# Attention pipeline rescheduled: projection, V, row-max and normalisation steps moved, unit numbering derived from the schedule, split waits moved into the max tiles

A Trainium2 kernel in raw Bass, reviewed for correctness before it was run.

## The reference

~~~python
import numpy as np
import jax
import jax.numpy as jnp
def _softmax(x, axis=-1):
    return jax.nn.softmax(x, axis=axis)
def _gelu(x):
    return jax.nn.gelu(x, approximate=True)
def _silu(x):
    return jax.nn.silu(x)
def _sigmoid(x):
    return jax.nn.sigmoid(x)
def _layernorm(x, axis=-1, eps=1e-05):
    m = jnp.mean(x, axis=axis, keepdims=True)
    v = jnp.var(x, axis=axis, keepdims=True)
    return (x - m) / jnp.sqrt(v + eps)
def _scatter_add(tgt, idx, src, axis=0):
    return tgt.at[idx].add(src)
def _segment_sum(src, seg, n):
    return jax.ops.segment_sum(src, seg, n)
kernel_name = 'mk_macaron_d1_jaxref_r8_30e8dd'
def setup_inputs(seed: int=0):
    np.random.seed(seed)
    _w = jnp.asarray
    def _L0_attn_setup():
        import jax, jax.numpy as jnp
        import numpy as np
        B, T, D = (4, 256, 128)
        NUM_HEADS, HEAD_DIM = (16, 64)
        ROPE_THETA = 10000.0
        def precompute_freqs_cis(dim, max_seq_len, theta=10000.0):
            inv_freq = 1.0 / theta ** (jnp.arange(0, dim, 2, dtype=jnp.float32) / dim)
            freqs = jnp.outer(jnp.arange(max_seq_len, dtype=jnp.float32), inv_freq)
            return (jnp.cos(freqs), jnp.sin(freqs))
        def apply_rotary_emb(x, cos, sin):
            c = cos[None, None, :, :]
            s = sin[None, None, :, :]
            x1, x2 = jnp.split(x.astype(jnp.float32), 2, axis=-1)
            return jnp.concatenate([x1 * c - x2 * s, x1 * s + x2 * c], axis=-1).astype(x.dtype)
        key = jax.random.key(seed)
        ks = jax.random.split(key, 5)
        scale = 1.0 / np.sqrt(D)
        return {'x': jax.random.normal(ks[0], (B, T, D), dtype=jnp.float32), 'wq': jax.random.normal(ks[1], (NUM_HEADS * HEAD_DIM, D), dtype=jnp.float32) * scale, 'wk': jax.random.normal(ks[2], (NUM_HEADS * HEAD_DIM, D), dtype=jnp.float32) * scale, 'wv': jax.random.normal(ks[3], (NUM_HEADS * HEAD_DIM, D), dtype=jnp.float32) * scale, 'wo': jax.random.normal(ks[4], (D, NUM_HEADS * HEAD_DIM), dtype=jnp.float32) * scale}
    _L0_attn_in = _L0_attn_setup()
    def _L0_ffn_setup():
        import jax, jax.numpy as jnp
        import numpy as np
        DIM = 128
        HIDDEN = 384
        SCALE = 1.0 / 127.0
        def _dequant(w_int, dtype):
            return w_int.astype(dtype) * jnp.asarray(SCALE, dtype)
        key = jax.random.key(seed)
        k_x, k_g, k_u, k_d = jax.random.split(key, 4)
        x = jax.random.normal(k_x, (4, 256, DIM), dtype=jnp.float32)
        w_gate = jax.random.randint(k_g, (HIDDEN, DIM), -127, 128, dtype=jnp.int32)
        w_up = jax.random.randint(k_u, (HIDDEN, DIM), -127, 128, dtype=jnp.int32)
        w_down = jax.random.randint(k_d, (DIM, HIDDEN), -127, 128, dtype=jnp.int32)
        return {'x': x, 'w_gate': w_gate, 'w_up': w_up, 'w_down': w_down}
    _L0_ffn_in = _L0_ffn_setup()
    _d = {'L0_attn_x': _L0_attn_in['x'], 'L0_attn_wq': _L0_attn_in['wq'], 'L0_attn_wk': _L0_attn_in['wk'], 'L0_attn_wv': _L0_attn_in['wv'], 'L0_attn_wo': _L0_attn_in['wo'], 'L0_ffn_w_gate': _L0_ffn_in['w_gate'], 'L0_ffn_w_up': _L0_ffn_in['w_up'], 'L0_ffn_w_down': _L0_ffn_in['w_down']}
    _x0 = _d['L0_attn_x']
    _d['L0_attn_x'] = jax.random.normal(jax.random.fold_in(jax.random.key(seed), 1), (4, 1024, 128), dtype=_x0.dtype)
    del _x0
    return _d
def reference(L0_attn_x, L0_attn_wq, L0_attn_wk, L0_attn_wv, L0_attn_wo, L0_ffn_w_gate, L0_ffn_w_up, L0_ffn_w_down):
    def _L0_attn_ref(x, wq, wk, wv, wo):
        import jax, jax.numpy as jnp
        import numpy as np
        B, T, D = (4, 256, 128)
        NUM_HEADS, HEAD_DIM = (16, 64)
        ROPE_THETA = 10000.0
        def precompute_freqs_cis(dim, max_seq_len, theta=10000.0):
            inv_freq = 1.0 / theta ** (jnp.arange(0, dim, 2, dtype=jnp.float32) / dim)
            freqs = jnp.outer(jnp.arange(max_seq_len, dtype=jnp.float32), inv_freq)
            return (jnp.cos(freqs), jnp.sin(freqs))
        def apply_rotary_emb(x, cos, sin):
            c = cos[None, None, :, :]
            s = sin[None, None, :, :]
            x1, x2 = jnp.split(x.astype(jnp.float32), 2, axis=-1)
            return jnp.concatenate([x1 * c - x2 * s, x1 * s + x2 * c], axis=-1).astype(x.dtype)
        batch, seq_len, _ = x.shape
        q = jnp.einsum('btd,od->bto', x, wq, preferred_element_type=jnp.float32)
        k = jnp.einsum('btd,od->bto', x, wk, preferred_element_type=jnp.float32)
        v = jnp.einsum('btd,od->bto', x, wv, preferred_element_type=jnp.float32)
        q = q.reshape(batch, seq_len, NUM_HEADS, HEAD_DIM).transpose(0, 2, 1, 3)
        k = k.reshape(batch, seq_len, NUM_HEADS, HEAD_DIM).transpose(0, 2, 1, 3)
        v = v.reshape(batch, seq_len, NUM_HEADS, HEAD_DIM).transpose(0, 2, 1, 3)
        cos, sin = precompute_freqs_cis(HEAD_DIM, seq_len, ROPE_THETA)
        q = apply_rotary_emb(q, cos, sin)
        k = apply_rotary_emb(k, cos, sin)
        scale = jnp.asarray(HEAD_DIM ** (-0.5), dtype=jnp.float32)
        scores = jnp.einsum('bhid,bhjd->bhij', q, k, preferred_element_type=jnp.float32) * scale
        causal = jnp.tril(jnp.ones((seq_len, seq_len), dtype=bool))
        scores = jnp.where(causal, scores, -jnp.inf)
        probs = jax.nn.softmax(scores, axis=-1).astype(x.dtype)
        out = jnp.einsum('bhij,bhjd->bhid', probs, v, preferred_element_type=jnp.float32).astype(x.dtype)
        out = out.transpose(0, 2, 1, 3).reshape(batch, seq_len, NUM_HEADS * HEAD_DIM)
        out = jnp.einsum('btd,od->bto', out, wo, preferred_element_type=jnp.float32)
        return out
    def _L0_ffn_ref(x, w_gate, w_up, w_down):
        import jax, jax.numpy as jnp
        import numpy as np
        DIM = 128
        HIDDEN = 384
        SCALE = 1.0 / 127.0
        def _dequant(w_int, dtype):
            return w_int.astype(dtype) * jnp.asarray(SCALE, dtype)
        wg = _dequant(w_gate, x.dtype)
        wu = _dequant(w_up, x.dtype)
        wd = _dequant(w_down, x.dtype)
        gate = jnp.einsum('bsd,hd->bsh', x, wg)
        up = jnp.einsum('bsd,hd->bsh', x, wu)
        h = jax.nn.silu(gate) * up
        return jnp.einsum('bsh,dh->bsd', h, wd)
    x = L0_attn_x
    x = x + 0.5 * _L0_ffn_ref(_layernorm(x, axis=-1), L0_ffn_w_gate, L0_ffn_w_up, L0_ffn_w_down)
    x = x + _L0_attn_ref(_layernorm(x, axis=-1), L0_attn_wq, L0_attn_wk, L0_attn_wv, L0_attn_wo)
    x = x + 0.5 * _L0_ffn_ref(_layernorm(x, axis=-1), L0_ffn_w_gate, L0_ffn_w_up, L0_ffn_w_down)
    return x
_drawn_inputs = setup_inputs
def setup_inputs(seed=0):
    import zlib
    import numpy as np
    out = dict(_drawn_inputs(seed))
    spreads = {}
    factors = {'L0_attn_wq': 8.0, 'L0_attn_wk': 8.0, 'L0_attn_wv': 8.0, 'L0_attn_wo': 8.0}
    for name, (base, spread) in spreads.items():
        noise = np.random.default_rng([zlib.crc32(name.encode()), seed]).standard_normal(out[name].shape)
        drawn = base * np.exp(spread * noise) if base else spread * noise
        out[name] = jnp.asarray(drawn.astype(out[name].dtype))
    for name, factor in factors.items():
        out[name] = (out[name] * factor).astype(out[name].dtype)
    return out
~~~

## The kernel before

This version passed the check below.

Parts that the change does not touch are left out, as marked.

~~~python
import concourse.bass as bass
from concourse import mybir
from contextlib import ExitStack
F32 = mybir.dt.float32
F32R = mybir.dt.float32r
BF16 = mybir.dt.bfloat16
INT32 = mybir.dt.int32
ACT = mybir.ActivationFunctionType
ALU = mybir.AluOpType
AX = mybir.AxisListType
BATCH, SEQ, DIM = 4, 1024, 128
HEADS, HEAD_DIM, HIDDEN = 16, 64, 384
TOKENS = BATCH * SEQ
ROPE_THETA = 10000.0
EPS = 1e-5
DEQUANT = 1.0 / 127.0
SCORE_SCALE = HEAD_DIM ** -0.5
P = 128
CHUNK = 512
N_CHUNKS = TOKENS // CHUNK
FF_TILES = HIDDEN // P
PAIRS = HEADS // 2
ALL_PAIRS = BATCH * PAIRS
BLOCKS = SEQ // P
HALF = HEAD_DIM // 2
MASKED = -1e30
EXP_AND_LN = "natural_log_exp_and_others"
def some(count):
    return not isinstance(count, int) or count > 0
def settle(engine):
    engine.nop(nofuse=True)
# ... lines 32 to 36 left out
def macaron_half(nc, tag, x, x_arrived, x_rest_arrived, weights, mean_of, eps_col, mem_a, mem_b, banks, xn_out, x_out, stored, prefetch):
    (gate_high, gate_low), (up_high, up_low), w_down = weights
    with ExitStack() as ctx:
        def sem(name):
            return ctx.enter_context(nc.semaphore(f"{tag}_{name}"))
        def sb(name, shape, dt=F32):
            return ctx.enter_context(nc.sbuf_tensor(f"{tag}_{name}", shape, dt))
# ... lines 44 to 59 left out
        K = FF_TILES
        PAIRS_OF_CHUNKS = N_CHUNKS // 2
        def cols(c):
            return bass.ds(c * CHUNK, CHUNK)
        def all_chunks(engine, chunk):
            for u in range(2):
# ... lines 66 to 71 left out
        with nc.Block() as block:
            @block.tensor
            def _(pe):
# ... lines 75 to 92 left out
                def product(out, high, low, u, k):
                    w = slice(k * P, (k + 1) * P)
                    nc.tensor.matmul(out, high[:, w], xn_high[u][:], start=True, stop=False)
                    nc.tensor.matmul(out, high[:, w], xn_low[u][:], start=False, stop=False)
                    return nc.tensor.matmul(out, low[:, w], xn_high[u][:], start=False, stop=True)
                def chunk(i, u, first, last):
                    c = 2 * i + u
                    def gate_up(k):
                        n, m = K * c + k, K * u + k
                        if k == 0:
                            pe.wait_ge(low_done, c + 1)
                        if not (first and m < 2):
                            pe.wait_ge(silu_done, n - 1)
                        product(gate[m % 2][:], gate_high, gate_low, u, k).then_inc(gate_full, 1)
                        if not (first and m < 2):
                            pe.wait_ge(hidden_done, n - 1)
                        product(up[m % 2][:], up_high, up_low, u, k).then_inc(up_full, 1)
                    def down_of(k):
                        n, m = K * c + k, K * u + k
                        pe.wait_ge(hidden_done, n + 1)
                        if k == 0 and not (first and u == 0):
                            pe.wait_ge(x_done, c)
                        nc.tensor.matmul(down[:], w_down[:, k, :], hidden[m % 2], start=(k == 0),
                                         stop=(k == K - 1)).then_inc(down_done, 1)
                    gate_up(0)
                    if not last:
                        if first and u == 0 and x_rest_arrived is not None:
                            pe.wait_ge(x_rest_arrived, 16)
                        if norm_b and not first:
                            pe.wait_ge(centred_b_done, c - 1)
                        mean_a(c + 2)
                    gate_up(1)
                    down_of(0)
                    if norm_b and not first:
                        variance_b(c - 2)
                    gate_up(2)
                    if not last:
                        variance_a(c + 2)
                    down_of(1)
                    if norm_b and not (first and u == 0):
                        mean_b(c - 1, N_CHUNKS if last else c + 3)
                    down_of(2)
                if x_arrived is not None:
# ... lines 136 to 145 left out
            def _(act):
# ... lines 147 to 163 left out
                def rstd_of_b(c):
# ... lines 165 to 169 left out
                    nc.scalar.activation(rstd_b[:], rstd_b[:], ACT.Exp, scale=-0.5).then_inc(rstd_b_done, 1)
                def chunk(i, u, first, last):
                    c = 2 * i + u
                    def silu_of(k):
                        n, m = K * c + k, K * u + k
                        act.wait_ge(gate_full, n + 1)
                        if not (first and m < 2):
                            act.wait_ge(hidden_done, n - 1)
                        nc.scalar.activation(silu[m % 2], gate[m % 2][:], ACT.Silu).then_inc(silu_done, 1)
# ... lines 179 to 185 left out
                    if not last:
                        rstd_of_a(c + 2)
                    if norm_b and not first:
                        rstd_of_b(c - 2)
                    if norm_b and not (first and u == 0):
                        square_of_b(c - 1, 1 - u)
                act.preload_act_table_set(EXP_AND_LN)
# ... lines 193 to 202 left out
            def _(dve):
                def centre_a(c):
# ... lines 205 to 207 left out
                    nc.vector.tensor_tensor(centred_a, x[:, cols(c)], mean[:], ALU.subtract).then_inc(centred_a_done, 1)
                def normalise_a(c, u, first):
                    dve.wait_ge(rstd_a_done, c + 1)
                    if some(c):
                        dve.wait_ge(low_done, c)
                    nc.vector.tensor_tensor(xn_a, centred_a, rstd_a[:], ALU.mult).then_inc(xn_a_done, 1)
                    dve.wait_ge(xn_a_done, c + 1)
                    if not first:
                        dve.wait_ge(up_full, K * (c - 1))
                    nc.vector.tensor_copy(xn_high[u][:], xn_a).then_inc(high_done, 1)
                    dve.wait_ge(high_done, c + 1)
                    nc.vector.tensor_tensor(xn_low[u][:], xn_a, xn_high[u][:].bitcast(F32), ALU.subtract).then_inc(low_done, 1)
                def centre_b(c, u):
# ... lines 221 to 223 left out
                    nc.vector.tensor_tensor(centred_b[u], x[:, cols(c)], mean[:], ALU.subtract).then_inc(centred_b_done, 1)
                def chunk(i, u, first, last):
                    c = 2 * i + u
                    def hidden_of(k):
                        n, m = K * c + k, K * u + k
                        dve.wait_ge(silu_done, n + 1)
                        dve.wait_ge(up_full, n + 1)
                        if not (first and m < 2):
                            dve.wait_ge(down_done, n - 1)
                        nc.vector.tensor_tensor(hidden[m % 2], silu[m % 2], up[m % 2][:], ALU.mult).then_inc(hidden_done, 1)
# ... lines 234 to 237 left out
                    hidden_of(2)
                    if norm_b and not (first and u == 0):
                        centre_b(c - 1, 1 - u)
                    dve.wait_ge(down_done, K * (c + 1))
# ... lines 242 to 266 left out
            def _(sp):
                def body(i):
                    for u in range(2):
                        c = 2 * i + u
                        if norm_b:
                            sp.wait_ge(xn_b_done, c + 1)
                            sp.dma_start(xn_out[:, cols(c)], xn_b[u]).then_inc(stored[u], 16)
                        else:
                            sp.wait_ge(x_done, c + 1)
                            sp.dma_start(x_out[:, cols(c)], x[:, cols(c)]).then_inc(stored[u], 16)
# ... lines 277 to 288 left out
def attention(nc, x, xn_dram, xn_stored, w_pairs, wo_pairs, xn_cur, w_cur, loaded, cos, sin, tables_arrived, constants,
# ... lines 290 to 292 left out
    with ctx:
        def sb(name, shape, dt=F32):
            return ctx.enter_context(nc.sbuf_tensor(name, shape, dt))
        def sem(name):
            return ctx.enter_context(nc.semaphore(name))
# ... lines 298 to 318 left out
        scores, out_bank = banks[0:2], banks[2:4]
        max_bank, proj_bank, norm_bank = banks[4:6], banks[6], banks[7]
        ahead_banks = banks[0:4]
        swapped_of, rotated_of = (swapped, inv_sum[:, 0, :]), (rotated, inv_sum[:, 1, :])
        t_cos_of, t_sin_of = (t_cos, head_out[:, 0, :]), (t_sin, head_out[:, 1, :])
        ones_done = sem("ones_done")
        wo_loaded = [sem(f"wo_loaded{u}") for u in range(2)]
        filled = [sem(f"filled{u}") for u in range(2)]
        v_copied = [sem(f"v_copied{u}") for u in range(2)]
        proj_full, proj_free = sem("proj_full"), sem("proj_free")
        swap_done, rope_done, add_done = sem("swap_done"), sem("rope_done"), sem("add_done")
        high_done, split_done = sem("high_done"), sem("split_done")
        max_full, max_free = sem("max_full"), sem("max_free")
        max_ready = sem("max_ready")
        scores_full, probs_done = sem("scores_full"), sem("probs_done")
        out_step, sum_step = sem("out_step"), sem("sum_step")
        norm_full, norm_free = sem("norm_full"), sem("norm_free")
        ln_sum_done, inv_done, head_done = sem("ln_sum_done"), sem("inv_done"), sem("head_done")
        STEPS = [(0, j) for j in (0, 1, 3, 2)] + [(1, j) for j in (0, 1, 7, 2, 6, 3, 5, 4)]
        LAST = [3, 11]
        NS = len(STEPS)
        DIAG = [s for s, (c, j) in enumerate(STEPS) if j >= 4 * c]
        SUMS = [s for s, (c, j) in enumerate(STEPS) if (c, j) != (1, 0)]
        MAX_TILES = [(h, i, c) for h in range(2) for i in range(BLOCKS) for c in range(i // 4 + 1)]
        NT = len(MAX_TILES) + 1
        TILES_OF_STEP = [3,3,3,3,3,3,3,3,0,0,0,0]
        FIRST_TILE = [sum(TILES_OF_STEP[:s]) for s in range(len(STEPS))]
        LAG = 2
        SLOTS = 4
        N_FILL = 16 * 14
        def first_col(s):
            c, j = STEPS[s]
            return max(0, P * (j - 4 * c))
        def proj_unit(p2, u, n):
            return 12 * p2 + 8 * u + n + 1
        def v_unit(quad, n):
            return 12 * quad + 4 + n + 1
        def sums_through(p, s):
            return len(SUMS) * p + len([t for t in SUMS if t <= s])
        def sums_before(p, s, back):
            return sums_through(p, s - back) if s >= back else sums_through(p - 1, s - back + NS)
        PROJ_AT = {1: 0, 3: 1, 5: 2, 7: 3}
        ROPE_AT = {s + 1: n for s, n in PROJ_AT.items()}
        SPLIT_AT = {s + 2: n for s, n in PROJ_AT.items()}
        ROWS_AT = 9
        V_AT = {(0, 9): 0, (0, 10): 1, (0, 11): 2, (1, 0): 3}
        block = ctx.enter_context(nc.Block())
        @block.tensor
        def _(pe):
            def project(p2, u, n, ahead=False):
                t, c = divmod(n, 2)
                if n == 0:
                    pe.wait_ge(loaded[u], 32 * (p2 + 1))
                freed = proj_unit(p2, u, 0 if ahead else n) - 1
                if some(freed):
                    pe.wait_ge(proj_free, freed)
                nc.tensor.matmul((ahead_banks[n] if ahead else proj_bank)[:], w_cur[:, u, t * P:(t + 1) * P], xn_cur[:, u, c * CHUNK:(c + 1) * CHUNK],
                                 start=True, stop=True).then_inc(proj_full, 1)
            def project_v(quad, n):
                if some(v_unit(quad, n) - 1):
                    pe.wait_ge(proj_free, v_unit(quad, n) - 1)
                for b in range(2):
                    last = nc.tensor.matmul(proj_bank[:, 256 * b:256 * (b + 1)],
                                            xn_cur[:, 0, (2 * n + b) * P:(2 * n + b + 1) * P], w_cur[:, 0, 256:512],
                                            start=True, stop=True)
                last.then_inc(proj_full, 1)
            def max_tile(p, u, k):
                h, i, c = MAX_TILES[k]
                w = CHUNK if c < i // 4 else P * (i % 4 + 1)
                if some(NT * p + k - 1 + (k == 0)):
                    pe.wait_ge(max_free, NT * p + k - 1 + (k == 0))
                rows = slice(HEAD_DIM * h, HEAD_DIM * (h + 1))
                nc.tensor.matmul(max_bank[k % 2][:, 0:w], high[u][0][rows, i * P:(i + 1) * P],
                                 high[u][1][rows, c * CHUNK:c * CHUNK + w], start=True, stop=True).then_inc(max_full, 1)
            def max_to_rows(p):
                pe.wait_ge(max_ready, p + 1)
                pe.wait_ge(max_free, NT * p + NT - 2)
                nc.tensor.matmul(max_bank[0][0:2 * BLOCKS, 0:P], max_all[:], ident[:], start=True, stop=True).then_inc(max_full, 1)
            def score(p, u, s, h):
                c, j = STEPS[s]
                x0 = first_col(s)
                q = slice(c * CHUNK + x0, (c + 1) * CHUNK)
                if some(2 * NS * p + 2 * s + h - 1):
                    pe.wait_ge(probs_done, 2 * NS * p + 2 * s + h - 1)
                nc.tensor.matmul(scores[h][:, x0:], k_hh[u][h][:, j * P:(j + 1) * P], q_hl[u][h][:, q], start=True, stop=False)
                if s in DIAG:
                    nc.tensor.matmul(scores[h][:, x0:x0 + P], ident16[:], mask16[:], start=False, stop=False)
                nc.tensor.matmul(scores[h][:, x0:], k_l1[u][h][:, j * P:(j + 1) * P], q_hm[u][h][:, q], start=False,
                                 stop=True).then_inc(scores_full, 1)
            def times_v(p, u, s):
                c, j = STEPS[s]
                x0 = first_col(s)
                if j == 0:
                    if some(2 * (p - 1) + c + 1):
                        pe.wait_ge(head_done, 2 * (p - 1) + c + 1)
                pe.wait_ge(probs_done, 2 * NS * p + 2 * s + 2)
                for h in range(2):
                    last = nc.tensor.matmul(out_bank[c][HEAD_DIM * h:HEAD_DIM * (h + 1), x0:],
                                            v_cur[:, u, j, HEAD_DIM * h:HEAD_DIM * (h + 1)], probs[:, s % SLOTS, h, x0:],
                                            start=(j == 0), stop=(s == LAST[c]))
                last.then_inc(out_step, 1)
            def sum_probs(p, c):
                pe.wait_ge(sum_step, sums_through(p, LAST[c]))
                if some(4 * p + 2 * c):
                    pe.wait_ge(norm_free, 4 * p + 2 * c)
                for h in range(2):
                    last = nc.tensor.matmul(norm_bank[HEAD_DIM * h:HEAD_DIM * (h + 1), :], ones64[:], psum_p[c][h][:],
                                            start=True, stop=True)
                last.then_inc(norm_full, 1)
            def project_out(p, i, u, c):
                if c == 0:
                    pe.wait_ge(wo_loaded[u], 16 * (i + 1))
                pe.wait_ge(head_done, 2 * p + c + 1)
                pe.wait_ge(norm_free, 4 * p + 2 * c + 1)
                nc.tensor.matmul(norm_bank[:], wo_cur[:, u, :], head_out[:, c, :], start=True, stop=True).then_inc(norm_full, 1)
            def pair(i, u, first, last):
                p = 2 * i + u
                has_prev, has_next, has_next2 = not (first and u == 0), not (last and u == 1), not last
                for s in range(NS):
                    if s == 0:
                        if first:
                            pe.wait_ge(ones_done, 4)
                        pe.wait_ge(filled[u], N_FILL * (i + 1))
                        pe.wait_ge(v_copied[u], 16 * (i + 1))
                    if s == 0 and has_next:
                        pe.wait_ge(split_done, 4 * (p + 2))
                    tiles = [FIRST_TILE[s] + k for k in range(TILES_OF_STEP[s]) if has_next]
                    for h in range(2):
                        score(p, u, s, h)
                        if tiles:
                            max_tile(p + 1, 1 - u, tiles.pop(0))
                    if s >= LAG:
                        times_v(p, u, s - LAG)
                    elif has_prev:
                        times_v(p - 1, 1 - u, s - LAG + NS)
                    for k in tiles:
                        max_tile(p + 1, 1 - u, k)
                    if s in PROJ_AT and has_next2:
                        project(i + 1, u, PROJ_AT[s])
                    if s == 2 and has_prev:
                        sum_probs(p - 1, 1)
                    if s == 4 and has_prev:
                        project_out(p - 1, i - 1 + u, 1 - u, 1)
                    if s == 6:
                        sum_probs(p, 0)
                    if s == 8:
                        project_out(p, i, u, 0)
                    if (u, s) in V_AT and has_next2:
                        project_v(i + 1, V_AT[u, s])
                    if s == ROWS_AT and has_next:
                        max_to_rows(p + 1)
            for n in range(4):
                project(0, 0, n, ahead=True)
            pe.wait_ge(split_done, 4)
            for k in range(NT - 1):
                max_tile(0, 0, k)
                if k % 3 == 1 and k < 12:
                    project_v(0, k // 3)
                elif k % 3 == 1:
                    project(0, 1, k // 3 - 4, ahead=True)
            max_to_rows(0)
            for u in range(2):
                pair(0, u, True, False)
            with pe.Fori(1, ALL_PAIRS // 2 - 1) as i:
                for u in range(2):
                    pair(i, u, False, False)
            for u in range(2):
                pair(ALL_PAIRS // 2 - 1, u, False, True)
            for s in range(NS - LAG, NS):
                times_v(ALL_PAIRS - 1, 1, s)
            sum_probs(ALL_PAIRS - 1, 1)
            project_out(ALL_PAIRS - 1, ALL_PAIRS // 2 - 1, 1, 1)
        @block.scalar
        def _(act):
            def swap(p2, u, n, ahead=False):
                act.wait_ge(proj_full, proj_unit(p2, u, n))
                used = 4 * (2 * p2 + u) + n - ahead
                if some(used):
                    act.wait_ge(rope_done, used)
                bank = ahead_banks[n] if ahead else proj_bank
                for g in range(4):
                    src = slice(HALF * (g ^ 1), HALF * (g ^ 1) + HALF)
                    last = nc.scalar.activation(swapped_of[ahead and n % 2][HALF * g:HALF * (g + 1), :], bank[src, :], ACT.Copy)
                last.then_inc(swap_done, 1)
            def keep_v(quad, n, copied0, copied1):
                act.wait_ge(proj_full, v_unit(quad, n))
                if n == 0:
                    if some(copied0):
                        act.wait_ge(v_copied[0], copied0)
                    if some(copied1):
                        act.wait_ge(v_copied[1], copied1)
                nc.scalar.activation(v_stage[:, 2 * n:2 * n + 2, :], proj_bank[:].rearrange("p (b d) -> p b d", b=2),
                                     ACT.Copy).then_inc(proj_free, 1)
            def exponentials(p, s, h):
                x0 = first_col(s)
                act.wait_ge(scores_full, 2 * NS * p + 2 * s + h + 1)
                if h == 0:
                    if some(NS * p + s - SLOTS + 1):
                        act.wait_ge(out_step, NS * p + s - SLOTS + 1)
                    if some(sums_before(p, s, SLOTS - 1)):
                        act.wait_ge(sum_step, sums_before(p, s, SLOTS - 1))
                nc.scalar.activation(probs[:, s % SLOTS, h, x0:], scores[h][:, x0:], ACT.Exp,
                                     scale=SCORE_SCALE).then_inc(probs_done, 1)
            def invert(p, c):
                act.wait_ge(norm_full, 4 * p + 2 * c + 1)
                if some(2 * p + c):
                    act.wait_ge(inv_done, 2 * p + c)
                nc.scalar.activation(ln_sum[:], norm_bank[:], ACT.Ln).then_inc(norm_free, 1)
                act.wait_ge(norm_free, 4 * p + 2 * c + 1)
                if some(2 * (p - 1) + c + 1):
                    act.wait_ge(head_done, 2 * (p - 1) + c + 1)
                nc.scalar.activation(inv_sum[:, c, :], ln_sum[:], ACT.Exp, scale=-1.0).then_inc(inv_done, 1)
            def pair(i, u, first, last):
                p = 2 * i + u
                has_prev, has_next2 = not (first and u == 0), not last
                for s in range(NS):
                    for h in range(2):
                        exponentials(p, s, h)
                    if s in PROJ_AT and has_next2:
                        swap(i + 1, u, PROJ_AT[s])
                    if s == 2 and has_prev:
                        invert(p - 1, 1)
                    if s == 6:
                        invert(p, 0)
                    if (u, s) in V_AT and has_next2:
                        keep_v(i + 1, V_AT[u, s], 16 * (i + 1), 16 * (i + 1))
            act.preload_act_table_set(EXP_AND_LN)
            for n in range(4):
                swap(0, 0, n, ahead=True)
            for n in range(4):
                keep_v(0, n, 0, 0)
            for n in range(4):
                swap(0, 1, n, ahead=True)
            for u in range(2):
                pair(0, u, True, False)
            with act.Fori(1, ALL_PAIRS // 2 - 1) as i:
                for u in range(2):
                    pair(i, u, False, False)
            for u in range(2):
                pair(ALL_PAIRS // 2 - 1, u, False, True)
            invert(ALL_PAIRS - 1, 1)
        @block.vector
        def _(dve):
            def rope_cos(p2, u, n, ahead=False):
                c, b = n % 2, ahead and n % 2
                m = 4 * (2 * p2 + u) + n
                dve.wait_ge(swap_done, m + 1)
                if some(m - ahead):
                    dve.wait_ge(add_done, m - ahead)
                bank = ahead_banks[n] if ahead else proj_bank
                nc.vector.tensor_tensor(t_cos_of[b][:], bank[:], cos[:, c * CHUNK:(c + 1) * CHUNK], ALU.mult).then_inc(proj_free, 1)
            def rope_sin(p2, u, n, ahead=False):
                c, b = n % 2, ahead and n % 2
                nc.vector.tensor_tensor(t_sin_of[b][:], swapped_of[b][:], sin[:, c * CHUNK:(c + 1) * CHUNK],
                                        ALU.mult).then_inc(rope_done, 1)
            def split_high(p2, u, n, ahead=False):
                t, c = divmod(n, 2)
                m = 4 * (2 * p2 + u) + n
                cols = slice(c * CHUNK, (c + 1) * CHUNK)
                if n == 0:
                    if some(N_FILL * p2):
                        dve.wait_ge(filled[u], N_FILL * p2)
                dve.wait_ge(add_done, m + 1)
                nc.vector.tensor_copy(high[u][t][:, cols], rotated_of[ahead and n % 2][:]).then_inc(high_done, 1)
            def split_low(p2, u, n, ahead=False):
                t, c = divmod(n, 2)
                m = 4 * (2 * p2 + u) + n
                cols = slice(c * CHUNK, (c + 1) * CHUNK)
                dve.wait_ge(high_done, m + 1)
                nc.vector.tensor_tensor(low[u][t][:, cols], rotated_of[ahead and n % 2][:],
                                        high[u][t][:, cols].bitcast(F32), ALU.subtract).then_inc(split_done, 1)
            def max_of(p, k):
                h, i, c = MAX_TILES[k]
                dve.wait_ge(max_full, NT * p + k + 1)
                col = slice(BLOCKS * h + i, BLOCKS * h + i + 1)
                if c < i // 4:
                    nc.vector.reduce_max(max_left[:, col], max_bank[k % 2][:], AX.X).then_inc(max_free, 1)
                else:
                    w = P * (i % 4 + 1)
                    if k:
# ... lines 599 to 608 left out
            def negate_rows(p, i, u):
                dve.wait_ge(max_full, NT * p + NT)
                if some(N_FILL * (i + u)):
                    dve.wait_ge(filled[1 - u], N_FILL * (i + u))
                nc.vector.tensor_scalar(neg_max_rows[:], max_bank[0][0:2 * BLOCKS, 0:P], -1.0, None,
                                        ALU.mult).then_inc(max_free, 1)
            def normalise(p, c):
                dve.wait_ge(inv_done, 2 * p + c + 1)
                dve.wait_ge(out_step, NS * p + LAST[c] + 1)
                if some(4 * (p - 1) + 2 * c + 2):
                    dve.wait_ge(norm_full, 4 * (p - 1) + 2 * c + 2)
                nc.vector.tensor_tensor(head_out[:, c, :], out_bank[c][:], inv_sum[:, c, :], ALU.mult).then_inc(head_done, 1)
            def add_to_x(p, batch, c):
                dve.wait_ge(norm_full, 4 * p + 2 * c + 2)
                cols = bass.ds(batch * SEQ + c * CHUNK, CHUNK)
                nc.vector.tensor_tensor(x[:, cols], norm_bank[:], x[:, cols], ALU.add).then_inc(norm_free, 1)
            def pair(i, u, first, last):
                p = 2 * i + u
                has_prev, has_next, has_next2 = not (first and u == 0), not (last and u == 1), not last
                for s in range(NS):
                    for k in range(3):
                        if has_next and k < TILES_OF_STEP[s]:
                            max_of(p + 1, FIRST_TILE[s] + k)
                        if has_next2:
                            if s in ROPE_AT and k == 2:
                                rope_cos(i + 1, u, ROPE_AT[s])
                                rope_sin(i + 1, u, ROPE_AT[s])
                            if s in SPLIT_AT and k == 2:
                                split_high(i + 1, u, SPLIT_AT[s])
                                split_low(i + 1, u, SPLIT_AT[s])
                    if s == ROWS_AT - 1 and has_next:
                        join_max(p + 1)
                    if s == ROWS_AT and has_next:
                        negate_rows(p + 1, i + u, 1 - u)
                    if s == 3 and has_prev:
                        normalise(p - 1, 1)
                    if s == 7:
                        normalise(p, 0)
                    if s == 5 and has_prev:
                        add_to_x(p - 1, (2 * i + u - 1) // PAIRS, 1)
                    if s == 9:
                        add_to_x(p, i // (PAIRS // 2), 0)
            def rotate_ahead(u):
                for n in range(5):
                    if n < 4:
                        rope_cos(0, u, n, ahead=True)
                        rope_sin(0, u, n, ahead=True)
                    if n > 0:
                        split_high(0, u, n - 1, ahead=True)
                        split_low(0, u, n - 1, ahead=True)
            dve.wait_ge(tables_arrived, 32)
            rotate_ahead(0)
            for k in range(NT - 1):
                max_of(0, k)
            join_max(0)
            negate_rows(0, 0, 0)
            rotate_ahead(1)
            for u in range(2):
                pair(0, u, True, False)
            with dve.Fori(1, ALL_PAIRS // 2 - 1) as i:
                for u in range(2):
                    pair(i, u, False, False)
            for u in range(2):
                pair(ALL_PAIRS // 2 - 1, u, False, True)
            normalise(ALL_PAIRS - 1, 1)
            add_to_x(ALL_PAIRS - 1, BATCH - 1, 1)
        @block.gpsimd
        def _(pool):
            def add_terms(p2, u, n, ahead=False):
                m, b = 4 * (2 * p2 + u) + n, ahead and n % 2
                pool.wait_ge(rope_done, m + 1)
                if some(m - ahead):
                    pool.wait_ge(split_done, m - ahead)
                nc.gpsimd.tensor_tensor(rotated_of[b][:], t_cos_of[b][:], t_sin_of[b][:], ALU.add).then_inc(add_done, 1)
            def add_probs(p, s):
                c, j = STEPS[s]
                x0 = first_col(s)
                if (c, j) == (1, 0):
                    return
                pool.wait_ge(probs_done, 2 * NS * p + 2 * s + 2)
                if j == 0 or (c, j) == (1, 1):
                    if some(4 * (p - 1) + 2 * c + 1):
                        pool.wait_ge(norm_full, 4 * (p - 1) + 2 * c + 1)
                else:
                    pool.wait_ge(sum_step, sums_through(p, s) - 1)
                if (c, j) == (0, 0):
                    settle(pool)
                for h in range(2):
# ... lines 697 to 700 left out
                    elif j == 1:
                        last = nc.gpsimd.tensor_tensor(acc[:, x0:], probs[:, (s - 1) % SLOTS, h, x0:], new, ALU.add)
                    else:
                        last = nc.gpsimd.tensor_tensor(acc[:, x0:], acc[:, x0:], new, ALU.add)
                last.then_inc(sum_step, 1)
            def pair(i, u, last):
                p = 2 * i + u
                for s in range(NS):
                    add_probs(p, s)
                    if s in ROPE_AT and not last:
# ... lines 711 to 726 left out
        def _(sp):
            def load(p2, u, batch, w_index):
                sp.dma_start(xn_cur[:, u, :], xn_dram[:, bass.ds(batch * SEQ, SEQ)]).then_inc(loaded[u], 16)
                sp.dma_start(w_cur[:, u, :], w_pairs[w_index]).then_inc(loaded[u], 16)
            def load_wo(u, w_index):
                sp.dma_start(wo_cur[:, u, :], wo_pairs[w_index]).then_inc(wo_loaded[u], 16)
            def fill(p, u):
                (qh, kh), (ql, kl) = high[u], low[u]
                sp.wait_ge(split_done, 4 * p + 4)
                settle(sp)
                if some(2 * NS * (p - 1)):
                    sp.wait_ge(scores_full, 2 * NS * (p - 1))
                for h in range(2):
                    rows = slice(HEAD_DIM * h, HEAD_DIM * (h + 1))
                    for dst, src in ((k_hh[u][h][0:HEAD_DIM, :], kh), (k_hh[u][h][HEAD_DIM:P, :], kh),
                                     (q_hl[u][h][0:HEAD_DIM, :], qh), (q_hl[u][h][HEAD_DIM:P, :], ql),
                                     (k_l1[u][h][0:HEAD_DIM, :], kl), (q_hm[u][h][0:HEAD_DIM, :], qh)):
                        sp.dma_start(dst.bitcast(F32), src[rows, :].bitcast(F32)).then_inc(filled[u], 16)
            def copy_v(p, quad, u):
                sp.wait_ge(proj_free, v_unit(quad, 3))
                settle(sp)
                if some(NS * (p - 1)):
                    sp.wait_ge(out_step, NS * (p - 1))
                sp.dma_start(v_cur[:, u, :, :], v_stage[:, :, u * P:(u + 1) * P]).then_inc(v_copied[u], 16)
            def send_max(p, u):
                sp.wait_ge(max_free, NT * (p + 1))
                for h in range(2):
                    sp.dma_start(q_hm[u][h][HEAD_DIM:HEAD_DIM + 1, :].bitcast(F32),
                                 neg_max_rows[BLOCKS * h:BLOCKS * (h + 1), :].bitcast(F32)).then_inc(filled[u], 16)
            def pair(i, u, first, last):
                p = 2 * i + u
                if not (last and u == 1):
                    fill(p + 1, 1 - u)
                    copy_v(p + 1, i + u, 1 - u)
                    if not (last or (last is None and u == 1)):
                        sp.wait_ge(proj_full, proj_unit(i + 1, u, 0) - 1 if not u else v_unit(i + 1, 3))
                        load(i + 1 + u, 1 - u, (2 * i + u + 3) // PAIRS, (2 * i + u + 3) % PAIRS)
                    if not (first and u == 0):
                        sp.wait_ge(norm_full, 4 * (p - 1) + 4)
                    load_wo(1 - u, (2 * i + u + 1) % PAIRS)
# ... lines 767 to 785 left out
def macaron(nc, x_t, w_gate_t, w_up_t, w_down_t, w_pairs, wo_pairs, cos_d, sin_d, y_t):
    xn_dram = nc.dram_tensor("xn_scratch", [P, TOKENS], F32, kind="Internal").ap()
    ctx = ExitStack()
    with ctx:
        def sb(name, shape, dt=F32):
            return ctx.enter_context(nc.sbuf_tensor(name, shape, dt))
# ... lines 792 to 802 left out
        banks = [ctx.enter_context(nc.psum_tensor(f"bank{i}", [P, CHUNK], F32)) for i in range(8)]
        def sem(name):
            return ctx.enter_context(nc.semaphore(name))
# ... lines 806 to 808 left out
        with ExitStack() as setup:
            w_int = [setup.enter_context(nc.sbuf_tensor(f"w_int{n}", [P, HIDDEN], INT32)) for n in range(3)]
            w_float = [setup.enter_context(nc.sbuf_tensor(f"w_float{n}", [P, HIDDEN], F32)) for n in range(2)]
            arrived = [setup.enter_context(nc.semaphore(f"w_arrived{n}")) for n in range(3)]
            constants = setup.enter_context(nc.semaphore("constants"))
            dequantised, high_done, low_done = (setup.enter_context(nc.semaphore(n)) for n in (
# ... lines 815 to 862 left out
        v_stage = shared_b[:].rearrange("p (b d) -> p b d", d=256)
        macaron_half(nc, "first", x, x_arrived, x_rest_arrived, weights, mean_of, eps_col, mem_a, mem_b, banks, xn_dram, None,
                     xn_stored, (xn_cur, w_cur, w_pairs, loaded))
        attention(nc, x, xn_dram, xn_stored, w_pairs, wo_pairs, xn_cur, w_cur, loaded, cos, sin, tables_arrived,
# ... lines 867 to 869 left out
def kernel(L0_attn_x, L0_attn_wq, L0_attn_wk, L0_attn_wv, L0_attn_wo, L0_ffn_w_gate, L0_ffn_w_up, L0_ffn_w_down):
# ... lines 871 to 873 left out
    def per_pair(w, heads):
        return np.asarray(w).reshape(-1, heads * HEAD_DIM, DIM).transpose(0, 2, 1)
    wq, wk = per_pair(L0_attn_wq, 2), per_pair(L0_attn_wk, 2)
    wv = np.repeat(per_pair(L0_attn_wv, 4), 2, axis=0)
# ... lines 878 to 892 left out
    args = [nc.dram_tensor(n, a.shape, mybir.dt.from_np(a.dtype), kind="ExternalInput").ap() for n, a in arrays.items()]
    y_t = nc.dram_tensor("y_t", [P, TOKENS], F32, kind="ExternalOutput").ap()
    macaron(nc, *args, y_t)
    r = run_bass_kernel_spmd(nc, [arrays], core_ids=[0])
    return np.asarray(r.results[0]["y_t"]).T.reshape(BATCH, SEQ, DIM)
~~~

## The change

The change spreads the look-ahead projections, V projections and softmax normalisation more evenly over the twelve steps of a head pair. Unit numbers for `proj_full` and `proj_free` are now looked up in `UNITS`, which is built from the schedule itself, with `AHEAD_UNITS` for the prologue order. The tensor engine no longer waits for all four splits at step 0. The row-max tiles wait for three splits at tile 0 and for the fourth at the first c=1 tile, and pair 0 waits for its score and output banks through `proj_free`.

~~~diff
--- before.py
+++ after.py
@@ -349,20 +349,27 @@
         def first_col(s):
             c, j = STEPS[s]
             return max(0, P * (j - 4 * c))
         def proj_unit(p2, u, n):
-            return 12 * p2 + 8 * u + n + 1
+            order = AHEAD_UNITS if isinstance(p2, int) and p2 == 0 else UNITS
+            return 12 * p2 + order.index((u, n)) + 1
         def v_unit(quad, n):
-            return 12 * quad + 4 + n + 1
+            order = AHEAD_UNITS if isinstance(quad, int) and quad == 0 else UNITS
+            return 12 * quad + order.index(("v", n)) + 1
         def sums_through(p, s):
             return len(SUMS) * p + len([t for t in SUMS if t <= s])
         def sums_before(p, s, back):
             return sums_through(p, s - back) if s >= back else sums_through(p - 1, s - back + NS)
-        PROJ_AT = {1: 0, 3: 1, 5: 2, 7: 3}
+        PROJ_AT = {1: 0, 3: 1, 6: 2, 9: 3}
         ROPE_AT = {s + 1: n for s, n in PROJ_AT.items()}
         SPLIT_AT = {s + 2: n for s, n in PROJ_AT.items()}
-        ROWS_AT = 9
-        V_AT = {(0, 9): 0, (0, 10): 1, (0, 11): 2, (1, 0): 3}
+        ROWS_AT = 8
+        V_AT = {(0, 5): 0, (0, 8): 1, (0, 11): 2, (1, 0): 3}
+        SUM_AT, NORMALISE_AT, OUT_AT, ADD_AT = (7, 2), (9, 3), (10, 4), (11, 5)
+        UNITS = [unit for u in range(2) for s in range(NS) for unit in
+                 [(u, PROJ_AT.get(s))] * (s in PROJ_AT) + [("v", V_AT.get((u, s)))] * ((u, s) in V_AT)]
+        AHEAD_UNITS = [(0, n) for n in range(4)] + [("v", n) for n in range(4)] + [(1, n) for n in range(4)]
+        FIRST_RIGHT = [c for _, _, c in MAX_TILES].index(1)
         block = ctx.enter_context(nc.Block())
         @block.tensor
         def _(pe):
             def project(p2, u, n, ahead=False):
@@ -384,8 +391,12 @@
                 last.then_inc(proj_full, 1)
             def max_tile(p, u, k):
                 h, i, c = MAX_TILES[k]
                 w = CHUNK if c < i // 4 else P * (i % 4 + 1)
+                if k == 0:
+                    pe.wait_ge(split_done, 4 * p + 3)
+                if k == FIRST_RIGHT:
+                    pe.wait_ge(split_done, 4 * p + 4)
                 if some(NT * p + k - 1 + (k == 0)):
                     pe.wait_ge(max_free, NT * p + k - 1 + (k == 0))
                 rows = slice(HEAD_DIM * h, HEAD_DIM * (h + 1))
                 nc.tensor.matmul(max_bank[k % 2][:, 0:w], high[u][0][rows, i * P:(i + 1) * P],
@@ -435,42 +446,42 @@
                 p = 2 * i + u
                 has_prev, has_next, has_next2 = not (first and u == 0), not (last and u == 1), not last
                 for s in range(NS):
                     if s == 0:
-                        if first:
+                        if first and u == 0:
                             pe.wait_ge(ones_done, 4)
+                            pe.wait_ge(proj_free, proj_unit(0, 1, 1))
                         pe.wait_ge(filled[u], N_FILL * (i + 1))
                         pe.wait_ge(v_copied[u], 16 * (i + 1))
-                    if s == 0 and has_next:
-                        pe.wait_ge(split_done, 4 * (p + 2))
                     tiles = [FIRST_TILE[s] + k for k in range(TILES_OF_STEP[s]) if has_next]
                     for h in range(2):
                         score(p, u, s, h)
                         if tiles:
                             max_tile(p + 1, 1 - u, tiles.pop(0))
+                    if first and u == 0 and s == LAG:
+                        pe.wait_ge(proj_free, proj_unit(0, 1, 3))
                     if s >= LAG:
                         times_v(p, u, s - LAG)
                     elif has_prev:
                         times_v(p - 1, 1 - u, s - LAG + NS)
                     for k in tiles:
                         max_tile(p + 1, 1 - u, k)
                     if s in PROJ_AT and has_next2:
                         project(i + 1, u, PROJ_AT[s])
-                    if s == 2 and has_prev:
+                    if s == SUM_AT[1] and has_prev:
                         sum_probs(p - 1, 1)
-                    if s == 4 and has_prev:
+                    if s == OUT_AT[1] and has_prev:
                         project_out(p - 1, i - 1 + u, 1 - u, 1)
-                    if s == 6:
+                    if s == SUM_AT[0]:
                         sum_probs(p, 0)
-                    if s == 8:
+                    if s == OUT_AT[0]:
                         project_out(p, i, u, 0)
                     if (u, s) in V_AT and has_next2:
                         project_v(i + 1, V_AT[u, s])
                     if s == ROWS_AT and has_next:
                         max_to_rows(p + 1)
             for n in range(4):
                 project(0, 0, n, ahead=True)
-            pe.wait_ge(split_done, 4)
             for k in range(NT - 1):
                 max_tile(0, 0, k)
                 if k % 3 == 1 and k < 12:
                     project_v(0, k // 3)
@@ -535,11 +546,11 @@
                     for h in range(2):
                         exponentials(p, s, h)
                     if s in PROJ_AT and has_next2:
                         swap(i + 1, u, PROJ_AT[s])
-                    if s == 2 and has_prev:
+                    if s == SUM_AT[1] and has_prev:
                         invert(p - 1, 1)
-                    if s == 6:
+                    if s == SUM_AT[0]:
                         invert(p, 0)
                     if (u, s) in V_AT and has_next2:
                         keep_v(i + 1, V_AT[u, s], 16 * (i + 1), 16 * (i + 1))
             act.preload_act_table_set(EXP_AND_LN)
@@ -639,15 +650,15 @@
                     if s == ROWS_AT - 1 and has_next:
                         join_max(p + 1)
                     if s == ROWS_AT and has_next:
                         negate_rows(p + 1, i + u, 1 - u)
-                    if s == 3 and has_prev:
+                    if s == NORMALISE_AT[1] and has_prev:
                         normalise(p - 1, 1)
-                    if s == 7:
+                    if s == NORMALISE_AT[0]:
                         normalise(p, 0)
-                    if s == 5 and has_prev:
+                    if s == ADD_AT[1] and has_prev:
                         add_to_x(p - 1, (2 * i + u - 1) // PAIRS, 1)
-                    if s == 9:
+                    if s == ADD_AT[0]:
                         add_to_x(p, i // (PAIRS // 2), 0)
             def rotate_ahead(u):
                 for n in range(5):
                     if n < 4:
~~~

## The check

The check is the build for the chip, then a run in the instruction-level simulator with its race detector on. The run must end, and the outputs must be finite and agree with the reference within bounds. The ways it can end:

A. it passes
B. a data race: two accesses to the same memory (SBUF, PSUM or DRAM) that nothing orders, a PSUM bank conflict among them
C. a semaphore race: a wait that different increments can meet, or an increment or clear that is not ordered with a wait and can change what the wait sees
D. deadlock or hang: instructions wait on each other for ever, whether the build finds the cycle, the simulator stops, or the run times out
E. NaN or inf turns up in an output or on the way
F. wrong values: finite, but they differ from the reference by more than the check allows
G. a read of memory that was never written or still holds another tile's data, or an access out of bounds
H. the build refuses the kernel: no space, an operand or instruction that the hardware rules do not allow, or a check of the builder such as low-precision accumulation
I. the chip stops the program with an error

## The review, before the run

**Unit numbering (highest risk).** PE issues in the loop:
- u=0: s1 (0,0), s3 (0,1), s5 v0, s6 (0,2), s8 v1, s9 (0,3), s11 v2.
- u=1: s0 v3, s1 (1,0), s3 (1,1), s6 (1,2), s9 (1,3).

`UNITS` enumerates u, then s, and gives exactly this list. No step holds both a projection and a V unit. ACT issues `swap` and `keep_v` in the same order. `AHEAD_UNITS` reproduces the old numbers for p2=0. Inside `Fori`, i+1 is not an int and i starts at 1, so `UNITS` is chosen correctly. Pair 0 uses p2=1, also `UNITS`.

**`proj_free`.** DVE and ACT both increment it, now alternating more often. Each loop unit waits for "own number − 1" before it writes `proj_bank`, so the increments stay totally ordered. In the prologue, v0 waits for 4 and (1,n) waits for 8.

**Early start of pair 0.** The old `split_done` wait also protected `ahead_banks`.
- Banks 0 and 1 are now covered by `proj_unit(0, 1, 1)` = 10. `rope_cos` follows `swap_done`, so the ACT reads are covered too.
- Banks 2 and 3 are covered by 12 before the first `times_v` at `s == LAG`. The projection at s=1 already waits for 12.
- The aliases in `inv_sum` and `head_out` are safe. ACT waits `rope_done` ≥ 8 in `swap(1,0,0)` before `invert(0,0)`. DVE waits `add_done` ≥ 8 before `normalise(0,0)`. PE reaches `split_done` ≥ 8 at tile 5, long before `invert(0,1)`.

**Max tiles.** Split order is q0, q1, k0, k1. Left tiles need three splits: `4 * p + 3`. The first c=1 tile is index 5 (four tiles for i=0..3, then i=4 c=0, then c=1), and it waits for `4 * p + 4`. DVE may still write k columns 512 to 1023 while PE reads 0 to 511; the bytes are disjoint. `split_low` waits `high_done`, so the third count implies the high half is written.

**`ROWS_AT` = 8.** The 24 tiles end at s=7. `join_max` runs at DVE s=7 after tile 23, as it already did back to back in the prologue. `max_to_rows` on PE s=8 waits `max_ready`. `negate_rows` waits for pair p's complete `filled` count, which PE needed at s=0.

**V staging.** `keep_v` n=0 at s=5 waits for both copies of the old quad. `copy_v(2i+1, i, 1)` needs `out_step` ≥ 12·2i, reached at PE s=1, and nothing ACT does after that. `copy_v` for the next quad waits for v3, number 8 in its group.

**Loads.** SP waits 12(i+1) before reloading slot 1, and v3's number before reloading slot 0. All (0,n) units precede v3 in `UNITS`.

**`norm_bank`.** Order stays sum(p−1,1) s2, out(p−1,1) s4, sum(p,0) s7, out(p,0) s10. DVE normalises at s9 and adds at s11. Counts 4p+1 to 4p+4 are unchanged, and the next sum waits for `norm_free` 4p+2.

**Deadlock.**
- PE s8 needs DVE s7 (rope 2, join), which needs ACT s6.
- PE s10 needs DVE s9, which needs ACT s7 and PE s7.
- PE s11 needs DVE s10, which needs ACT s9 and PE s9.
- DVE s11 needs Pool s10, which needs ACT s10.

Every edge points to an earlier step or an earlier place in the same step. The last pairs skip look-ahead consistently on all engines.

**Rope and split buffers.** ROPE at 2, 4, 7, 10 and SPLIT at 3, 5, 8, 11 keep rope, add, split in sequence. Pool reads the same table through `ROPE_AT`.

**Numerics and operands.** No arithmetic, shape or dtype changes.

The least trusted place is the overlap of pair 0's first scores with `rotate_ahead(1)`, because a hidden alias among the omitted allocations would race there. The visible aliases are closed.

A 83%, B 6%, C 2%, D 4%, E 0.5%, F 2%, G 1%, H 1%, I 0.5%.

Forecast: A

## The result

The version passed the check.

## An earlier try

An earlier version of this change failed with a data race:

~~~text
PsumBankConflict: PSUM bank conflict (core 0): PE WRITE(bank0) and the earlier Activation READ(bank0) both use PSUM bank 0, partitions 0-31, and nothing orders them: the earlier instruction is Activation instruction #94 and engine PE is only synchronized with Activation instructions through #92. Two engines may not access one 2048-byte PSUM bank within the same 32-partition quadrant at the same time, reads included and whether or not their bytes overlap (here partitions 0-31 on Activation and 0-127 on PE): the bank is one single-ported RAM per partition and the hardware does not arbitrate. On trn2 the NEFF runs to completion and NRT reports TRAINIUM_NC_ERROR_TYPE_PSUM_COLLISION (NRT_EXEC_COMPLETED_WITH_ERR, code 1004), a colliding read can return corrupted data and a colliding Activation or DVE write is mostly dropped; measured for every pairing of a PE write, an Activation read or write and a DVE read or write in one block, clean across quadrants and across banks. Order the two with a semaphore wait, or put them on different banks. (neuron-cc's scheduler fences such pairs, in a pass concourse does not run; Tile serializes the accesses to each PSUM bank.)
[cut]
~~~

From that version to this one:

~~~diff
--- before.py
+++ after.py
@@ -441,27 +441,30 @@
                     pe.wait_ge(wo_loaded[u], 16 * (i + 1))
                 pe.wait_ge(head_done, 2 * p + c + 1)
                 pe.wait_ge(norm_free, 4 * p + 2 * c + 1)
                 nc.tensor.matmul(norm_bank[:], wo_cur[:, u, :], head_out[:, c, :], start=True, stop=True).then_inc(norm_full, 1)
             def pair(i, u, first, last):
                 p = 2 * i + u
                 has_prev, has_next, has_next2 = not (first and u == 0), not (last and u == 1), not last
                 for s in range(NS):
                     if s == 0:
-                        if first:
+                        if first and u == 0:
                             pe.wait_ge(ones_done, 4)
+                            pe.wait_ge(proj_free, proj_unit(0, 1, 1))
                         pe.wait_ge(filled[u], N_FILL * (i + 1))
                         pe.wait_ge(v_copied[u], 16 * (i + 1))
                     tiles = [FIRST_TILE[s] + k for k in range(TILES_OF_STEP[s]) if has_next]
                     for h in range(2):
                         score(p, u, s, h)
                         if tiles:
                             max_tile(p + 1, 1 - u, tiles.pop(0))
+                    if first and u == 0 and s == LAG:
+                        pe.wait_ge(proj_free, proj_unit(0, 1, 3))
                     if s >= LAG:
                         times_v(p, u, s - LAG)
                     elif has_prev:
                         times_v(p - 1, 1 - u, s - LAG + NS)
                     for k in tiles:
                         max_tile(p + 1, 1 - u, k)
                     if s in PROJ_AT and has_next2:
                         project(i + 1, u, PROJ_AT[s])
                     if s == SUM_AT[1] and has_prev:
~~~

## Which parts matter

Each of these was run through the same check:

- the change without its part at lines 439 to 444 (from `if first:`) of the kernel before: passed the check
- the change without its part at lines 450 to 464 (from `if s >= LAG:`) of the kernel before: deadlocked ("DeadlockException: Deadlock detected! / simulate(): machine quiescent with 6 timeline(s) still parked — deadlock: /   core 0 I-1179: parked on SemWait { wait: SyncWait { sync_type: semaphore, id: 163, ant_name: Some("head_done"), wait_mode: sem_ge_imm, wait_value: Some(1), wait_reg: None }, receive_overhead_ns: 12 }")

## Why

The version passed, so the places below are ones where the order holds. Two are decided by runs, the rest by reading.

**Pair 0's first scores against the prologue's swaps.** `scores` is `banks[0:2]`, `out_bank` is `banks[2:4]`, and `ahead_banks` is `banks[0:4]`. In the kernel before, the step-0 wait `pe.wait_ge(split_done, 4 * (p + 2))` asked for 8 at p=0. That stood behind every `rope_cos(0, 1, n)`, and each of those waits for its `swap_done`.

The earlier try had already dropped that wait and had nothing in its place. It failed with PE writing bank 0 while an earlier Activation read of bank 0, partitions 0-31, was unordered. The Activation code that reads bank 0 in 32-partition pieces is `swap`. The swap for (0, 0, 0) is closed, because `project(0, 1, 0, ahead=True)` waits for `proj_free` 8. That leaves `swap(0, 1, 0)` against `score(0, 0, 0, 0)`.

Now `pe.wait_ge(proj_free, proj_unit(0, 1, 1))` stands before the first score. `AHEAD_UNITS` puts (1, 1) at index 9, so the value is 10. Ten increments are four `rope_cos` of u=0, four `keep_v`, and the first two `rope_cos` of u=1, and no other ten can come first.

The run without the part at lines 439 to 444 passed. It does not show that this wait is idle: that run put the old `split_done` wait back. The earlier try is the run with neither.

**Banks 2 and 3.** The wait at `s == LAG` asks for `proj_free` 12 before the first `times_v`. By reading, it repeats an order that exists already: `project(1, 0, 0)` at s=1 waits for `proj_unit(1, 0, 0) - 1`, which is 12. Removing this wait alone: not run.

**`project_out` on PE must move along with `normalise` on DVE.** Leaving out the part at lines 450 to 464 put `sum_probs(p, 0)` back at s=6 and `project_out(p, i, u, 0)` back at s=8, while the other engines kept the new steps. The run deadlocked on `head_done` ≥ 1.

- On PE, step 8 of pair 0 has `project_out(0, 0, 0, 0)` first and `max_to_rows(1)` later in the same step.
- On DVE, step 8 has `negate_rows(1, ...)`, and `normalise(0, 0)`, which raises `head_done` to 1, stands at step 9.
- `negate_rows` waits for `max_full` 50, which `max_to_rows(1)` gives. So PE waits for DVE's step 9, and DVE's step 8 waits for PE's instruction behind that wait.

In the full change `OUT_AT[0]` is 10, so `max_to_rows` at 8 and `normalise` at 9 both come first. That part also held the `s == LAG` wait, but the cycle above does not pass through it.

**Unit numbers.** The loop now issues (0,0), (0,1), v0, (0,2), v1, (0,3), v2, v3, then (1,0) to (1,3). `UNITS` is built in that order. With the old formula, `swap(1, 0, 2)` would wait for unit 15, which is now v0 (not run). v3 is number 8 and the last user of slot 0, so the `load` behind `v_unit(i + 1, 3)` stays safe.

**Split waits in `max_tile`.** Tiles 0 to 4 read k columns below 512 and both q halves, hence three splits. The first c=1 tile is index 5 and waits for `4 * p + 4`. For pairs 0 and 1, a count one lower at tile 0 would let PE read a k half that DVE may still be writing (not run). At tile 5 the split wait repeats an order that exists already: `max_free` at `NT * p + 4` stands behind `max_of(p, 3)`, which DVE issues after all four splits of that pair.

The evidence does not settle whether the new schedule is faster, nor which of the moved steps needed to move.

## On a chip

A simulator pass gives no timing on a chip, so the gain from the new schedule is open. That a missed order on a PSUM bank can end as a PSUM collision status with bad reads, not a stall, rests on the PSUM page of the Trainium skill and on the tool message; that none is left rests on the waits in the code and the passing run.

## The review in hindsight

The forecast was right. The step that decided it was "The old `split_done` wait also protected `ahead_banks`", followed by the count "Banks 0 and 1 are now covered by `proj_unit(0, 1, 1)` = 10". That looks at what the deleted wait had been holding apart besides its named data, and it is exactly where the earlier try failed. The remark that "The projection at s=1 already waits for 12" is also correct by the code.

There is a gap. The deadlock list gives "PE s10 needs DVE s9" but leaves out that `negate_rows` on DVE at s=8 needs `max_to_rows` on PE at s=8. The run with PE's `sum_probs` and `project_out` left at their old steps closes its cycle through that edge. The sentence "Every edge points to an earlier step or an earlier place in the same step" is true of this version, but the edge that a half-moved schedule breaks was never written down.

## What to carry to other kernels

When a wait is removed or moved later, list everything that it ordered, PSUM banks shared through an alias included, and not only the data that its semaphore is named for. The earlier try lost a bank's protection in this way.

When steps of a schedule move, write down each engine's order within a step and every wait between engines, and move all engines together. Here PE's `project_out`, left on its old step, deadlocked. A run that leaves a part out and thereby restores an older, stronger wait says nothing about whether the new wait is needed.
